# A change to a kernel

A Trainium2 kernel in raw Bass. Each change is traced through the code before it is run; then its result is given, and at the end why.

## The inputs

From the reference program:

~~~python
kernel_name = 'mk_seq_postln_d1_jaxref_r8_9aef4d'
~~~

The reference program's inputs, by name, type and shape:

~~~text
L0_attn_x: float32 [2, 2048, 128]
L0_attn_Wq: float32 [128, 512]
L0_attn_Wk: float32 [128, 512]
L0_attn_Wv: float32 [128, 128]
L0_attn_Wb: float32 [128, 4]
L0_attn_Wg: float32 [128, 128]
L0_attn_Wo: float32 [128, 128]
L0_attn_norm_w: float32 [32]
L0_ffn_gate_w: float32 [8, 128]
L0_ffn_w1: float32 [8, 128, 448]
L0_ffn_w2: float32 [8, 448, 128]
L0_ffn_w3: float32 [8, 128, 448]
~~~

## The kernel

This version passes the check below. Parts that the changes do not touch are left out, as marked.

~~~python
from contextlib import ExitStack
import numpy as np
import concourse.bass as bass
from concourse import mybir
F32 = mybir.dt.float32
BF16 = mybir.dt.bfloat16
I32 = mybir.dt.int32
U32 = mybir.dt.uint32
ALU = mybir.AluOpType
ACT = mybir.ActivationFunctionType
AX = mybir.AxisListType
P = 128
B, S, D = 2, 2048, 128
H, DK, DV = 4, 128, 32
E, F, TOPK = 8, 448, 2
# ... lines 16 to 20 left out
U = 2 * H
# ... lines 22 to 24 left out
HALF = CAP // 2
# ... lines 26 to 33 stand in the diff
        return
    eng.wait_ge(sem, value)
def apart(eng):
    eng.nop(nofuse=True)
class Link:
    def __init__(self, eng, sem):
        self.eng, self.sem, self.n, self.off = eng, sem, 0, 0
    def __call__(self, ins):
        ins.then_inc(self.sem, 1)
# ... lines 43 to 49 left out
def bc(ap, axis, n):
# ... lines 51 to 57 stand in the diff
    ad_d = nc.dram_tensor("a_diag", (U * 4, 2 * BLK), F32, kind="Internal").ap()
# ... lines 59 to 63 left out
    with ctx:
        def sb(name, shape, dt=F32):
            return ctx.enter_context(nc.sbuf_tensor(name, shape, dt))
        def sem(name):
            return ctx.enter_context(nc.semaphore(name))
        ps = ctx.enter_context(nc.psum_tensor("ps", [P, 8, 512], F32))
        ident = sb("ident", [P, P])
        strict = sb("strict", [P, P])
        upper = sb("upper", [P, P])
# ... lines 73 to 81 left out
        keep_s = sb("keep_s", [P, NP + 1])
# ... lines 83 to 94 stand in the diff
        gt = sb("gt", [P, E])
        xTs = sb("xTs", [P, 2, 2 * P])
        xk = sb("xk", [P, 2, 2, D])
        KT = sb("KT", [P, 2, H, 2 * P])
        QT = sb("QT", [P, 2, H, 2 * P])
# ... lines 100 to 108 stand in the diff
        rr = sb("rr", [P, U])
# ... lines 110 to 118 stand in the diff
        prod = sb("prod", [64, 240])
# ... lines 120 to 129 left out
        St = sb("St", [P, H * DV])
# ... lines 131 to 145 stand in the diff
        ve = sb("ve", [P, 2])
        vl = sb("vl", [P, 2])
        rstd = sb("rstd", [P, 2])
        x1 = sb("x1", [P, 2, 2, D])
        x1T = sb("x1T", [P, 2 * P])
# ... lines 151 to 194 left out
        xk_ld = [sem("xk_ld0"), sem("xk_ld1")]
        filled = sem("filled")
        freed_act = sem("freed_act")
        freed_dve = sem("freed_dve")
# ... lines 199 to 205 stand in the diff
        m32_ready = sem("m32_ready")
# ... lines 207 to 214 left out
        chain_mm = sem("chain_mm")
        r_ready = sem("r_ready")
        s_ready = sem("s_ready")
# ... lines 218 to 228 stand in the diff
        x1_ready = sem("x1_ready")
        x1_st = [sem("x1_st0"), sem("x1_st1")]
        x1T_ready = sem("x1T_ready")
# ... lines 232 to 234 left out
        slot_ready = sem("slot_ready")
        scat = [sem("scat0"), sem("scat1")]
# ... lines 237 to 257 left out
        def phase_a(eng, step, link=None, per_body=0):
# ... lines 259 to 269 left out
            step(NP - 1, 1, False, True, True)
# ... lines 271 to 277 stand in the diff
            def load_xT(r, par):
                wait(sp, filled, 12 * (r - 2) + 10)
                sp.dma_start(xTs[:, par, :], xT[:, bass.ds(r * 2 * P, 2 * P)]).then_inc(xT_ld[par], 16)
            blocks = ad_d.rearrange("b (k x) -> (b k) x", x=BLK)[:, 0:512].rearrange("b (r c) -> b r c", c=32)[:, :, 0:16]
            def step(p, par, s1, main, outq):
# ... lines 283 to 293 left out
                if main:
                    wait(sp, r1_ready, p - 1)
                    sp.dma_start(xk[:, par], x_v[:, bass.ds(p * 2, 2), :]).then_inc(xk_ld[par], 16)
                if s1:
                    sp.wait_ge(freed_dve, 4 * q + 2)
                    apart(sp)
                    for k in range(4):
                        sp.dma_start(ad_d[k::4, 0:1024].rearrange("u (r c) -> r u c", c=32),
                                     A[32 * k:32 * k + 32, 1 - par, :, 32 * k:32 * k + 32]).then_inc(a_st, 16)
# ... lines 303 to 305 left out
                if outq:
                    wait(sp, x1_ready, p)
                    sp.dma_start(x1_v[:, bass.ds(2 * p - 2, 2), :], x1[:, 1 - par]).then_inc(x1_st[1 - par], 16)
# ... lines 309 to 316 left out
            sp.wait_ge(x1_st[0], 16 * (NP // 2))
            sp.wait_ge(x1_st[1], 16 * (NP // 2))
            sp.wait_ge(scat[0], 64 * (NP // 2))
# ... lines 320 to 364 left out
        def _(pe):
            mm = nc.tensor.matmul
            fill_bank = [g % 3 for g in range(12)]
            ZB, WB, CB, OB, MB = 3, 4, 5, 6, 7
            pe.wait_ge(w_ld, W_LOADS)
            pe.wait_ge(consts_pool, 5)
            def act_free(q, n):
                wait(pe, freed_act, 8 * q + n)
            def dve_free(q, n):
                wait(pe, freed_dve, 4 * q + n)
            def kt(q, par, g):
# ... lines 376 to 384 left out
                last.then_inc(filled, 1)
            def k_tok(q, par, j):
                if j == 0:
                    dve_free(q - 1, 4)
                else:
# ... lines 390 to 410 stand in the diff
                              start=True, stop=True)
# ... lines 412 to 418 stand in the diff
                              QT[:, par, h, P * j:P * j + P], start=True, stop=True)
                last.then_inc(filled, 1)
# ... lines 421 to 466 left out
            def ks(p, par, j):
                if isinstance(p, int) and p == 0 and j == 0:
                    pe.wait_ge(consts_dve, 1)
                else:
                    pe.wait_ge(s_ready, 2 * p + j)
                for h in range(H):
# ... lines 473 to 482 stand in the diff
                    pe.wait_ge(lvl_act, 3 * p + 3)
                for h in range(H):
# ... lines 485 to 513 stand in the diff
                for j in range(2):
                    last = nc.tensor.transpose(ps[:, MB, P * j:P * j + P], x1[:, par, j, :], ident[:])
                last.then_inc(out_mm, 1)
            def logits(q):
                pe.wait_ge(x1T_ready, q + 1)
                for j in range(2):
                    last = mm(ps[:, MB, E * j:E * j + E], x1T[:, P * j:P * j + P], gt[:], start=True, stop=True)
                last.then_inc(out_mm, 1)
            def cum(q):
                pe.wait_ge(M_ready, q + 1)
                mm(ps[:, MB, 0:E], tri[:], M[:, 0, :], start=True, stop=True)
                mm(ps[:, MB, E:2 * E], tri[:], M[:, 1, :], start=True, stop=False)
                mm(ps[:, MB, E:2 * E], ones[:], M[:, 0, :], start=False, stop=True)
# ... lines 527 to 588 stand in the diff
                wait(pe, xeT_ready, 2 * n)
                for i in range(CT):
                    last = nc.tensor.transpose(ps[:, i // 4, P * (i % 4):P * (i % 4) + P], xe[:, par, i, :], ident[:])
# ... lines 592 to 612 left out
            pe.wait_ge(slot_ready, NP)
# ... lines 614 to 629 left out
        def _(act):
            link = Link(act, link_act)
            af = nc.scalar.activation
            nc.scalar.preload_act_table_set("natural_log_exp_and_others")
            fill_bank = [g % 3 for g in range(12)]
            ZB, WB, CB, OB, MB = 3, 4, 5, 6, 7
            def rsqrt(out_ap, ln_ap, in_ap):
                link(af(ln_ap, in_ap, ACT.Ln))
                return af(out_ap, ln_ap, ACT.Exp, scale=-0.5)
# ... lines 639 to 656 stand in the diff
                   ACT.Copy, scale=SCALE).then_inc(freed_act, 1)
# ... lines 658 to 670 stand in the diff
                        if g == 0:
# ... lines 672 to 679 stand in the diff
                    for k in range(4):
# ... lines 681 to 730 stand in the diff
                wait(act, h_mm, 8 * (n - 1))
                af(xeT[:, par, 0:512], ps[:, 0, :], ACT.Copy).then_inc(xeT_ready, 1)
                af(xeT[:, par, 512:CAP], ps[:, 1, 0:CAP - 512], ACT.Copy).then_inc(xeT_ready, 1)
            def gate(n, s):
                act.wait_ge(h_mm, 8 * n + s + 1)
                wait(act, h_ready, 8 * n + s - 1)
                af(hs[:, s % 2, :], ps[0:FW, 2 + s % 2, 0:HALF], ACT.Silu).then_inc(hs_ready, 1)
            def y_out(n, par):
# ... lines 739 to 741 left out
                af(ye[:, par, 4, :], ps[:, 7, 0:P], ACT.Copy).then_inc(ye_ready, 1)
# ... lines 743 to 766 left out
            with act.Fori(0, NP // 2) as i:
                link.enter(i, 2)
                for par in range(2):
                    act.wait_ge(cve_ready, 2 * i + par + 1)
                    rsqrt(rstd[:], vl[:], ve[:]).then_inc(crstd_ready, 1)
            link.leave(NP // 2)
        @block.vector
        def _(dve):
            link = Link(dve, link_dve)
            v = nc.vector
            fill_bank = [g % 3 for g in range(12)]
            ZB, WB, CB, OB, MB = 3, 4, 5, 6, 7
            for t in (TT, x64, St, carry):
                v.memset(t[:], 0.0)
# ... lines 781 to 786 stand in the diff
            link(v.tensor_scalar(pbit[:], pidx[:], 16, None, ALU.bitwise_and))
            link(v.tensor_copy(pcol[:], pbit[:]))
            link(v.tensor_scalar(high[:], pcol[:], 1.0 / 16, None, ALU.mult))
            link(v.tensor_scalar(low[:], high[:], -1.0, 1.0, ALU.mult, ALU.add))
# ... lines 791 to 793 left out
            v.tensor_copy(tri[:], upper[:])
            link(v.memset(ones[:], 1.0))
            v.tensor_copy(M[:, 0, :], tri[:, 0:E]).then_inc(consts_dve, 1)
# ... lines 797 to 814 stand in the diff
                                                op0=ALU.mult, op1=ALU.subtract))
                    v.transpose(x32[:].rearrange("p u c -> p (u c)"),
# ... lines 817 to 837 stand in the diff
                    for m in (1, 0):
                        s = slice(64 * m, 64 * m + 32)
                        last = v.tensor_scalar(TT[s, :, 64 * m + 32:64 * m + 64],
                                               ps[s, WB, 0:256].rearrange("p (u c) -> p u c", u=U), -1.0, None, ALU.mult)
                    link(last)
# ... lines 843 to 885 stand in the diff
                link(last)
                apart(dve)
                for j in range(2):
                    last = v.bn_aggr(mv[:, j, :], bst[:, j, :])
# ... lines 890 to 906 stand in the diff
            def chain_r(p, par, j):
                dve.wait_ge(chain_mm, 8 * p + 4 * j + 1)
                if j == 0:
                    dve.wait_ge(gate_ready, 2 * p + 2)
                link(v.tensor_tensor(tmp[:].rearrange("p (h d) -> p h d", h=H),
                                     ps[:, CB, 0:128].rearrange("p (h d) -> p h d", h=H),
                                     bc(c2[:, par, H * j:H * j + H], 2, DV), ALU.mult))
                v.tensor_tensor(R[:], Vp[:, par, j, :], tmp[:], ALU.subtract).then_inc(r_ready, 1)
            def chain_s(p, j):
                dve.wait_ge(chain_mm, 8 * p + 4 * j + 3)
                if j == 0:
                    v.tensor_tensor(St[:], St[:], ps[:, CB, 256:384], ALU.add).then_inc(s_ready, 1)
                else:
                    link(v.tensor_tensor(St[:], St[:], ps[:, CB, 256:384], ALU.add))
                    v.tensor_scalar(St[:], St[:], keep_s[:, bass.ds(p, 1)], None, ALU.mult).then_inc(s_ready, 1)
            def route(q):
                dve.wait_ge(out_mm, 5 * q + 4)
                link(v.tensor_copy(lg[:], ps[:, MB, 0:2 * E].rearrange("p (j e) -> p j e", j=2)))
                apart(dve)
                for j in range(2):
                    last = v.max(v8[:, j, :], lg[:, j, :])
                link(last)
                apart(dve)
                for j in range(2):
                    last = v.max_index(i8[:, j, :], v8[:, j, :], lg[:, j, :])
                v.tensor_scalar(nm[:], v8[:, :, 0], -1.0, None, ALU.mult).then_inc(nm_ready, 1)
                dve.wait_ge(nm_ready, q + 1)
                link(v.tensor_copy(idxf[:], i8[:, :, 0:TOPK]))
                link(v.tensor_tensor(oh[:].rearrange("p j k e -> p (j k) e"), bc(iota8[:], 1, 4),
                                     bc(idxf[:].rearrange("p j k -> p (j k)"), 2, E), ALU.is_equal))
                v.tensor_tensor(M[:], oh[:, :, 0, :], oh[:, :, 1, :], ALU.add).then_inc(M_ready, 1)
            def place(q, p, par):
                dve.wait_ge(out_mm, 5 * q + 5)
# ... lines 940 to 979 left out
            def combine(p, par):
# ... lines 981 to 992 left out
                moments(yb).then_inc(cve_ready, 1)
# ... lines 994 to 1014 left out
        def _(pool):
# ... lines 1016 to 1022 stand in the diff
                            pattern=[[-1, P]], channel_multiplier=1).then_inc(consts_pool, 1)
            g.affine_select(out=strict[:], in_=strict[:], compare_op=ALU.is_ge, fill=0.0, base=-1,
                            pattern=[[-1, P]], channel_multiplier=1).then_inc(consts_pool, 1)
            g.affine_select(out=upper[:], in_=upper[:], compare_op=ALU.is_ge, fill=0.0, base=0,
                            pattern=[[1, P]], channel_multiplier=-1).then_inc(consts_pool, 1)
            by16 = mask16[:].rearrange("p (b c) -> p b c", c=16)
            link(g.affine_select(out=by16, in_=by16, compare_op=ALU.is_ge, fill=0.0, base=0,
# ... lines 1030 to 1035 stand in the diff
            link(g.affine_select(out=by32, in_=by32, compare_op=ALU.is_ge, fill=0.0, base=31,
                                 pattern=[[32, 4], [0, 32]], channel_multiplier=-1))
            link(g.affine_select(out=by32, in_=by32, compare_op=ALU.is_ge, fill=0.0, base=15,
                                 pattern=[[0, 4], [-1, 32]], channel_multiplier=0))
            g.iota(pidx[:], pattern=[[0, 1]], base=0, channel_multiplier=1).then_inc(consts_pool, 1)
            g.iota(iota8[:], pattern=[[1, E]], base=0, channel_multiplier=0,
                   allow_small_or_imprecise_dtypes=True).then_inc(consts_pool, 1)
            link(g.affine_select(out=id16[:], in_=id16[:], compare_op=ALU.not_equal, fill=1.0, base=0,
                                 pattern=[[-1, 16], [1, 16]], channel_multiplier=0))
            def solve(q):
# ... lines 1046 to 1049 left out
                for j in range(15):
                    n = 15 - j
                    pr_ = prod[:, 0:n * (j + 1)].rearrange("p (i c) -> p i c", c=j + 1)
                    link(g.tensor_tensor(pr_, bc(ab[:, j + 1:, j], 2, j + 1), bc(xs[:, 0, j, 0:j + 1], 1, n), ALU.mult))
                    link(g.tensor_tensor(xs[:, 0, j + 1:, 0:j + 1], xs[:, 0, j + 1:, 0:j + 1], pr_, ALU.subtract))
# ... lines 1055 to 1072 stand in the diff
                    g.tensor_tensor(m32[:], A[:, npar], bc(mask32[:], 1, U), ALU.mult).then_inc(m32_ready, 1)
                    solve(q)
                if outq:
                    pool.wait_ge(slot_ready, p)
# ... lines 1077 to 1079 left out
                    for j in range(2):
                        for k in range(TOPK):
# ... lines 1082 to 1098 stand in the diff
                wait(pool, yo_ready, p - 1)
                apart(pool)
                for k in range(4):
                    g.indirect_dma_start(
                        out=gb[:, par, k, :], out_offset=None, in_=ys_d[:, :],
                        in_offset=bass.IndirectOffsetOnAxis(ap=gi[:, par, k:k + 1], axis=0)).then_inc(gb_ld[par], 16)
# ... lines 1105 to 1107 left out
            gather(1, 1)
# ... lines 1109 to 1115 stand in the diff
           L0_ffn_gate_w, L0_ffn_w1, L0_ffn_w2, L0_ffn_w3):
    import concourse.bacc as bacc
    from concourse.bass_utils import run_bass_kernel_spmd
    x = np.ascontiguousarray(L0_attn_x).reshape(B * S, D)
# ... lines 1120 to 1127 stand in the diff
        "w1": np.ascontiguousarray(L0_ffn_w1), "w2": np.ascontiguousarray(L0_ffn_w2),
        "w3": np.ascontiguousarray(L0_ffn_w3),
# ... lines 1130 to 1136 left out
~~~

## The check

Each version is built for the chip and then run in the instruction-level simulator with its race detector on. The run must end, and the outputs must be finite and agree with the reference within bounds. A version can fail by a data race, a semaphore race, a deadlock, NaN or inf, wrong values, a read of memory that it has not written, or a refusal by the build. The simulator fills memory that was never written with NaN and refuses most reads of bytes that still belong to an earlier tile.

## Change 1, to the kernel above

~~~diff
--- before.py
+++ after.py
@@ -26,8 +26,8 @@
 EPS = 1e-5
 SCALE = DK ** -0.5
 BLK = 16 * 32 + 16
-VW = 2 * H * DV + H
-W_LOADS = 16 * (5 + H)
+VW = H * DV + H
+W_LOADS = 16 * (6 + H)
 LOOP0, LOOP1 = 2, NP - 2
 def wait(eng, sem, value):
     if isinstance(value, int) and value <= 0:
@@ -51,7 +51,7 @@
     shape = list(ap.shape)
     shape.insert(axis, n)
     return ap.unsqueeze(axis).to_broadcast(shape)
-def build(nc, x, xT, Wq, Wk, Wvgb, Wo, norm_w, gateT, w1, w2, w3, out):
+def build(nc, x, xT, Wq, Wk, Wvb, Wg, Wo, norm_w, gateT, w1, w2, w3, out):
     xs_d = nc.dram_tensor("slots_in", (ROWS + SPARE, D), F32, kind="Internal").ap()
     ys_d = nc.dram_tensor("slots_out", (ROWS + SPARE, D), F32, kind="Internal").ap()
     x1_d = nc.dram_tensor("x1_store", (NT * P, D), F32, kind="Internal").ap()
@@ -83,12 +83,16 @@
         keep_c = sb("keep_c", [P, NP + 1])
         base = sb("base", [P, NP + 1])
         id16 = sb("id16", [64, 16, 16])
+        heads = sb("heads", [P, P])
+        eps = sb("eps", [P, 1])
+        one = sb("one", [P, 1])
         zeros = sb("zeros", [P, 8 * P])
         mask16 = sb("mask16", [P, P])
         mask32 = sb("mask32", [P, P])
         wq = sb("wq", [P, H * DK])
         wk = sb("wk", [P, H * DK])
-        wvgb = sb("wvgb", [P, VW])
+        wvb = sb("wvb", [P, VW])
+        wg = sb("wg", [P, H * DV])
         wo0 = sb("wo0", [P, D])
         wo = sb("wo", [P, D])
         nw = sb("nw", [P, 1])
@@ -100,9 +104,10 @@
         K = sb("K", [P, 2, 2, H * DK])
         A = sb("A", [P, 2, U, P])
         PT = sb("PT", [P, 2, U, P])
-        VG = sb("VG", [P, 2, 2 * H * DV])
+        V = sb("V", [P, 2, H * DV])
+        G = sb("G", [P, 2 * P])
         Vp = sb("Vp", [P, 2, 2, H * DV])
-        silu = sb("silu", [P, 2, 2, H * DV])
+        silu = sb("silu", [P, 2, 2 * P])
         c2 = sb("c2", [P, 2, U])
         ss = sb("ss", [P, U])
         ssp = sb("ssp", [P, U])
@@ -110,9 +115,12 @@
         lnk = sb("lnk", [P, U])
         rk = sb("rk", [P, U])
         br = sb("br", [P, U])
-        eg = sb("eg", [P, 2, H * DV + H])
-        gden = sb("gden", [P, 2, H * DV + H])
-        sig = sb("sig", [P, 2, H * DV + H])
+        eb = sb("eb", [P, 2, H])
+        bden = sb("bden", [P, U])
+        beta = sb("beta", [P, U])
+        eg = sb("eg", [P, 2 * P])
+        lsg = sb("lsg", [P, 2 * P])
+        sg = sb("sg", [P, 2 * P])
         junk = sb("junk", [P, U, P])
         ab = sb("ab", [64, 16, 16])
         xs = sb("xs", [64, 2, 16, 16])
@@ -131,15 +139,12 @@
         tmp = sb("tmp", [P, H * DV])
         R = sb("R", [P, H * DV])
         dl = sb("dl", [P, H * DV])
-        o = sb("o", [P, 2, H * DV])
-        osq = sb("osq", [P, 2, H * DV])
-        oss = sb("oss", [P, U])
-        oms = sb("oms", [P, U])
-        oln = sb("oln", [P, U])
-        orms = sb("orms", [P, U])
-        on = sb("on", [P, 2, H * DV])
-        og = sb("og", [P, 2, H * DV])
-        oT = sb("oT", [P, 2 * P])
+        o = sb("o", [P, 2 * P])
+        osq = sb("osq", [P, 2 * P])
+        oln = sb("oln", [P, 2 * P])
+        orms = sb("orms", [P, 2 * P])
+        on = sb("on", [P, 2 * P])
+        og = sb("og", [P, 2 * P])
         r1 = sb("r1", [P, 2, D])
         bst = sb("bst", [P, 2, 6])
         mv = sb("mv", [P, 2, 2])
@@ -199,7 +204,7 @@
         ssp_ready = sem("ssp_ready")
         rk_ready = sem("rk_ready")
         br_ready = sem("br_ready")
-        sig_ready = sem("sig_ready")
+        sg_ready = sem("sg_ready")
         gate_ready = sem("gate_ready")
         a_st = sem("a_st")
         ab_ld = sem("ab_ld")
@@ -218,11 +223,9 @@
         d_ready = sem("d_ready")
         o_ready = sem("o_ready")
         osq_ready = sem("osq_ready")
-        oms_ready = sem("oms_ready")
         orms_ready = sem("orms_ready")
         og_ready = sem("og_ready")
         out_mm = sem("out_mm")
-        oT_ready = sem("oT_ready")
         r1_ready = sem("r1_ready")
         ve_ready = sem("ve_ready")
         rstd_ready = sem("rstd_ready")
@@ -271,7 +274,7 @@
             step(NP, 0, False, False, True)
         @block.sync
         def _(sp):
-            for dst, src in ((wk, Wk), (wvgb, Wvgb), (wq, Wq), (wo0, Wo), (gt, gateT)):
+            for dst, src in ((wk, Wk), (wvb, Wvb), (wg, Wg), (wq, Wq), (wo0, Wo), (gt, gateT)):
                 sp.dma_start(dst[:], src[:, :]).then_inc(w_ld, 16)
             for h in range(H):
                 sp.dma_start(nw[h * DV:(h + 1) * DV, :], norm_w.rearrange("(d o) -> d o", o=1)).then_inc(w_ld, 16)
@@ -390,21 +393,23 @@
                     act_free(q, 1)
                 mm(ps[:, fill_bank[2 + j], :], xTs[:, par, P * j:P * j + P], wk[:, :],
                    start=True, stop=True).then_inc(filled, 1)
-            def vgb(q, par, j):
-                act_free(q, 2 + j)
-                mm(ps[:, fill_bank[4 + j], 0:VW], xTs[:, par, P * j:P * j + P], wvgb[:, :],
-                   start=True, stop=True).then_inc(filled, 1)
+            def vb(q, par):
+                act_free(q, 2)
+                for j in range(2):
+                    last = mm(ps[:, fill_bank[4], VW * j:VW * j + VW], xTs[:, par, P * j:P * j + P], wvb[:],
+                              start=True, stop=True)
+                last.then_inc(filled, 1)
             def kk(q, par, j):
-                act_free(q, 4 + j)
+                act_free(q, 3 + j)
                 for h in range(H):
                     kc = KT[:, par, h, P * j:P * j + P]
-                    last = mm(ps[:, fill_bank[6 + j], P * h:P * h + P], kc, kc, start=True, stop=True)
+                    last = mm(ps[:, fill_bank[5 + j], P * h:P * h + P], kc, kc, start=True, stop=True)
                 last.then_inc(filled, 1)
+            def gate_t(q, par):
+                act_free(q, 5)
+                mm(ps[:, fill_bank[7], 0:2 * P], wg[:], xTs[:, par, :], start=True, stop=True).then_inc(filled, 1)
             def qt(q, par, g):
-                if g == 0:
-                    act_free(q, 6)
-                else:
-                    dve_free(q, 1)
+                dve_free(q, 1 + g)
                 for k in range(2):
                     h = 2 * g + k
                     last = mm(ps[:, fill_bank[8 + g], 256 * k:256 * k + 256], wq[:, DK * h:DK * h + DK], xTs[:, par, :],
@@ -412,7 +417,6 @@
                 last.then_inc(filled, 1)
             def kq(q, par, j):
                 if j == 0:
-                    dve_free(q, 2)
                     act_free(q, 8)
                 for h in range(H):
                     last = mm(ps[:, fill_bank[10 + j], P * h:P * h + P], KT[:, par, h, P * j:P * j + P],
@@ -473,10 +477,12 @@
                     last = mm(ps[:, CB, 32 * h:32 * h + 32], KT[:, par, h, P * j:P * j + P], St[:, 32 * h:32 * h + 32],
                               start=True, stop=True)
                 last.then_inc(chain_mm, 1)
-                wait(pe, o_ready, 2 * p + j)
+            def qs(p, par, j):
+                if j == 0:
+                    wait(pe, o_ready, p)
                 for h in range(H):
-                    mm(ps[:, OB, 32 * h:32 * h + 32], QT[:, par, h, P * j:P * j + P], St[:, 32 * h:32 * h + 32],
-                       start=(h == 0), stop=False, skip_group_check=True)
+                    mm(ps[32 * h:32 * h + 32, OB, P * j:P * j + P], St[:, 32 * h:32 * h + 32],
+                       QT[:, par, h, P * j:P * j + P], start=True, stop=False, skip_group_check=True)
             def t_r(p, j):
                 pe.wait_ge(r_ready, 2 * p + j + 1)
                 if j == 0:
@@ -485,29 +491,29 @@
                     last = mm(ps[:, CB, 128 + 32 * h:160 + 32 * h], TT[:, H * j + h, :], R[:, 32 * h:32 * h + 32],
                               start=True, stop=True)
                 last.then_inc(chain_mm, 1)
-            def p_d(p, par, j):
+            def k_d(p, par, j):
                 pe.wait_ge(d_ready, 2 * p + j + 1)
                 for h in range(H):
                     last = mm(ps[:, CB, 256 + 32 * h:288 + 32 * h], K[:, par, j, DK * h:DK * h + DK],
                               dl[:, 32 * h:32 * h + 32], start=True, stop=True)
                 last.then_inc(chain_mm, 1)
+            def p_d(p, par, j):
                 if j == 0:
                     pe.wait_ge(freed_dve, 4 * p + 4)
                 for h in range(H):
-                    last = mm(ps[:, OB, 32 * h:32 * h + 32], PT[:, par, H * j + h, :], dl[:, 32 * h:32 * h + 32],
-                              start=False, stop=(h == H - 1), skip_group_check=True)
+                    last = mm(ps[32 * h:32 * h + 32, OB, P * j:P * j + P],
+                              dl[:, 32 * h:32 * h + 32], PT[:, par, H * j + h, :],
+                              start=False, stop=True, skip_group_check=True)
                 last.then_inc(chain_mm, 1)
-            def o_t(q):
+            def o_sums(q):
+                pe.wait_ge(osq_ready, q + 1)
+                wait(pe, slot_ready, q)
+                mm(ps[:, MB, 0:2 * P], heads[:], osq[:], start=True, stop=True).then_inc(out_mm, 1)
+            def o_proj(q):
                 pe.wait_ge(og_ready, q + 1)
-                wait(pe, slot_ready, q)
-                for j in range(2):
-                    last = nc.tensor.transpose(ps[:, MB, P * j:P * j + P], og[:, j, :], ident[:])
-                last.then_inc(out_mm, 1)
-            def o_proj(q):
-                pe.wait_ge(oT_ready, q + 1)
                 pe.wait_ge(wo_ready, 1)
                 for j in range(2):
-                    last = mm(ps[:, MB, P * j:P * j + P], oT[:, P * j:P * j + P], wo[:], start=True, stop=True)
+                    last = mm(ps[:, MB, P * j:P * j + P], og[:, P * j:P * j + P], wo[:], start=True, stop=True)
                 last.then_inc(out_mm, 1)
             def x1_t(q, par):
                 pe.wait_ge(x1_ready, q + 1)
@@ -527,62 +533,66 @@
                 mm(ps[:, MB, 2 * E:3 * E], ones[:], M[:, 0, :], start=True, stop=False)
                 mm(ps[:, MB, 2 * E:3 * E], ones[:], M[:, 1, :], start=False, stop=True).then_inc(out_mm, 1)
             def step(p, par, s1, main, outq):
-                q, npar = p + 1, 1 - par
+                q, npar, o_ = p + 1, 1 - par, p - 1
+                if outq:
+                    ks(o_, npar, 1)
                 if s1:
                     kt(q, npar, 0)
+                if outq:
+                    qs(o_, npar, 1)
+                if s1:
                     kt(q, npar, 1)
+                if outq:
+                    t_r(o_, 1)
+                if s1:
+                    k_tok(q, npar, 0)
+                if outq:
+                    k_d(o_, npar, 1)
+                    p_d(o_, npar, 1)
+                if s1:
+                    k_tok(q, npar, 1)
+                    vb(q, npar)
+                    kk(q, npar, 0)
+                    kk(q, npar, 1)
+                if outq:
+                    o_sums(o_)
                 if main:
                     z_32(p)
                 if s1:
-                    k_tok(q, npar, 0)
-                    k_tok(q, npar, 1)
+                    gate_t(q, npar)
                 if main:
                     w_32(p)
                 if s1:
-                    vgb(q, npar, 0)
-                if outq:
-                    o_t(p - 1)
+                    qt(q, npar, 0)
                 if main:
                     z_64(p, par)
-                if s1:
-                    vgb(q, npar, 1)
+                if outq:
+                    o_proj(o_)
+                if s1:
+                    qt(q, npar, 1)
                 if main:
                     w_64(p)
                 if s1:
-                    kk(q, npar, 0)
-                if outq:
-                    o_proj(p - 1)
+                    kq(q, npar, 0)
                 if main:
                     z_128(p, par)
-                if s1:
-                    kk(q, npar, 1)
+                if outq:
+                    x1_t(o_, npar)
+                if s1:
+                    kq(q, npar, 1)
                 if main:
                     w_128(p)
                 if outq:
-                    x1_t(p - 1, npar)
-                if s1:
-                    qt(q, npar, 0)
+                    logits(o_)
                 if main:
                     ks(p, par, 0)
-                if s1:
-                    qt(q, npar, 1)
-                if main:
+                    qs(p, par, 0)
                     t_r(p, 0)
                 if outq:
-                    logits(p - 1)
-                if main:
+                    cum(o_)
+                if main:
+                    k_d(p, par, 0)
                     p_d(p, par, 0)
-                    ks(p, par, 1)
-                if s1:
-                    kq(q, npar, 0)
-                if main:
-                    t_r(p, 1)
-                if outq:
-                    cum(p - 1)
-                if s1:
-                    kq(q, npar, 1)
-                if main:
-                    p_d(p, par, 1)
             phase_a(pe, step)
             def flip(n, par):
                 pe.wait_ge(xe_ld[par], 8 * n + 16 - 8 * par)
@@ -639,18 +649,27 @@
             def k_out(q, par, j):
                 act.wait_ge(filled, 12 * q + 3 + j)
                 if j == 0:
-                    wait(act, chain_mm, 8 * (q - 1))
+                    wait(act, chain_mm, 8 * (q - 2) + 7)
                     wait(act, br_ready, q)
                 af(K[:, par, j, :], ps[:, fill_bank[2 + j], :], ACT.Copy)
                 for h in range(H):
                     last = af(junk[:, H * j + h, :], ps[:, fill_bank[2 + j], DK * h:DK * h + DK], ACT.Square,
                               accum_out=ss[:, H * j + h:H * j + h + 1])
                 last.then_inc(freed_act, 1)
-            def vg_out(q, j):
-                act.wait_ge(filled, 12 * q + 5 + j)
+            def vb_out(q):
+                act.wait_ge(filled, 12 * q + 5)
                 wait(act, gate_ready, 2 * q)
-                af(eg[:, j, :], ps[:, fill_bank[4 + j], H * DV:VW], ACT.Exp, scale=-1.0)
-                af(VG[:, j, :], ps[:, fill_bank[4 + j], 0:2 * H * DV], ACT.Copy).then_inc(freed_act, 1)
+                both = ps[:, fill_bank[4], 0:2 * VW].rearrange("p (j c) -> p j c", j=2)
+                af(eb[:], both[:, :, H * DV:], ACT.Exp, scale=-1.0)
+                af(V[:], both[:, :, 0:H * DV], ACT.Copy).then_inc(freed_act, 1)
+            def g_out(q):
+                act.wait_ge(filled, 12 * q + 8)
+                af(G[:], ps[:, fill_bank[7], 0:2 * P], ACT.Copy)
+                ins = af(eg[:], ps[:, fill_bank[7], 0:2 * P], ACT.Exp, scale=-1.0)
+                ins.then_inc(freed_act, 1)
+                act.wait_ge(freed_act, 8 * q + 6)
+                link(af(lsg[:], eg[:], ACT.Ln, bias=one[:]))
+                af(sg[:], lsg[:], ACT.Exp, scale=-1.0).then_inc(sg_ready, 1)
             def q_out(q, par, g):
                 act.wait_ge(filled, 12 * q + 9 + g)
                 af(QT[:, par, 2 * g:2 * g + 2, :], ps[:, fill_bank[8 + g], :].rearrange("p (h t) -> p h t", h=2),
@@ -658,13 +677,12 @@
             def delta(p, j):
                 act.wait_ge(chain_mm, 8 * p + 4 * j + 2)
                 af(dl[:], ps[:, CB, 128:256], ACT.Copy).then_inc(d_ready, 1)
-            def o_out(p, j):
-                act.wait_ge(chain_mm, 8 * p + 4 * j + 4)
-                if j == 0:
-                    wait(act, og_ready, p)
-                af(o[:, j, :], ps[:, OB, 0:H * DV], ACT.Copy).then_inc(o_ready, 1)
+            def o_out(p, par):
+                act.wait_ge(chain_mm, 8 * p + 8)
+                wait(act, og_ready, p)
+                af(o[:], ps[:, OB, 0:2 * P], ACT.Copy).then_inc(o_ready, 1)
             def step(p, par, s1, main, outq):
-                q, npar = p + 1, 1 - par
+                q, npar, o_ = p + 1, 1 - par, p - 1
                 if s1:
                     for g in range(2):
                         act.wait_ge(filled, 12 * q + g + 1)
@@ -672,8 +690,23 @@
                             wait(act, chain_mm, 8 * (q - 2) + 5)
                         af(KT[:, npar, 2 * g:2 * g + 2, :], ps[:, fill_bank[g], :].rearrange("p (h t) -> p h t", h=2),
                            ACT.Copy).then_inc(freed_act, 1)
+                if outq:
+                    delta(o_, 1)
+                if s1:
                     k_out(q, npar, 0)
+                if outq:
+                    o_out(o_, npar)
+                if s1:
                     k_out(q, npar, 1)
+                    vb_out(q)
+                    act.wait_ge(ssp_ready, q + 1)
+                    rsqrt(rk[:], lnk[:], ssp[:]).then_inc(rk_ready, 1)
+                if outq:
+                    act.wait_ge(out_mm, 5 * o_ + 1)
+                    link(af(oln[:], ps[:, MB, 0:2 * P], ACT.Ln, scale=1.0 / DV, bias=eps[:]))
+                    af(orms[:], oln[:], ACT.Exp, scale=-0.5).then_inc(orms_ready, 1)
+                if s1:
+                    g_out(q)
                 if main:
                     act.wait_ge(lvl_dve, 4 * p + 2)
                     wait(act, chain_mm, 8 * (p - 1) + 6)
@@ -681,50 +714,34 @@
                         s = slice(32 * k, 32 * k + 32)
                         last = af(TT[s, :, 32 * k:32 * k + 32], x32T[s, :, :], ACT.Copy)
                     last.then_inc(lvl_act, 1)
-                if s1:
-                    vg_out(q, 0)
-                if outq:
-                    act.wait_ge(out_mm, 5 * (p - 1) + 1)
-                    af(oT[:], ps[:, MB, 0:256], ACT.Copy).then_inc(oT_ready, 1)
-                if s1:
-                    act.wait_ge(ssp_ready, q + 1)
-                    rsqrt(rk[:], lnk[:], ssp[:]).then_inc(rk_ready, 1)
-                    vg_out(q, 1)
-                if main:
                     wait(act, lvl_mm, 6 * p)
                     for k in range(2):
                         s = slice(32 * k, 32 * k + 32)
                         last = af(x64[s, :, 32 * k:32 * k + 32], x32[s, :, :], ACT.Copy)
                     last.then_inc(x64_diag, 1)
+                if s1:
+                    q_out(q, npar, 0)
+                    q_out(q, npar, 1)
+                if outq:
+                    act.wait_ge(ve_ready, p)
+                    rsqrt(rstd[:], vl[:], ve[:]).then_inc(rstd_ready, 1)
                 if main:
                     act.wait_ge(lvl_mm, 6 * p + 5)
                     af(z128[:], ps[0:64, ZB, :].rearrange("p (u c) -> p u c", u=U), ACT.Copy).then_inc(lvl_act, 1)
                 if outq:
-                    act.wait_ge(ve_ready, p)
-                    rsqrt(rstd[:], vl[:], ve[:]).then_inc(rstd_ready, 1)
+                    act.wait_ge(out_mm, 5 * o_ + 3)
+                    af(x1T[:], ps[:, MB, 0:256], ACT.Copy).then_inc(x1T_ready, 1)
                 if main:
                     act.wait_ge(lvl_mm, 6 * p + 6)
                     af(TT[0:64, :, 64:128], ps[0:64, WB, :].rearrange("p (u c) -> p u c", u=U), ACT.Copy,
                        scale=-1.0).then_inc(lvl_act, 1)
-                if outq:
-                    act.wait_ge(out_mm, 5 * (p - 1) + 3)
-                    af(x1T[:], ps[:, MB, 0:256], ACT.Copy).then_inc(x1T_ready, 1)
-                if s1:
-                    q_out(q, npar, 0)
-                    q_out(q, npar, 1)
-                if main:
-                    delta(p, 0)
-                    o_out(p, 0)
                 if outq:
                     act.wait_ge(nm_ready, p)
                     for j in range(2):
                         last = af(e8[:, j, :], v8[:, j, :], ACT.Exp, bias=nm[:, j:j + 1], accum_out=es[:, j:j + 1])
                     last.then_inc(e8_ready, 1)
                 if main:
-                    delta(p, 1)
-                    o_out(p, 1)
-                    act.wait_ge(oms_ready, p + 1)
-                    rsqrt(orms[:], oln[:], oms[:]).then_inc(orms_ready, 1)
+                    delta(p, 0)
             phase_a(act, step, link, ACT_LINKS)
             def turn(n, par):
                 act.wait_ge(xeT_mm, n + 1)
@@ -781,6 +798,8 @@
             for t, at in ((keep_s, PB - 1), (keep_c, PB)):
                 link(v.memset(t[:], 1.0))
                 v.memset(t[:, at:at + 1], 0.0)
+            v.memset(eps[:], EPS)
+            v.memset(one[:], 1.0)
             link(v.memset(base[:], -1.0))
             v.memset(base[:, PB + 1:], float(E * CAP - 1))
             dve.wait_ge(consts_pool, 6)
@@ -797,18 +816,32 @@
             dve.wait_ge(w_ld, W_LOADS)
             v.tensor_scalar(wo[:], wo0[:], nw[:], None, ALU.mult).then_inc(wo_ready, 1)
             def step(p, par, s1, main, outq):
-                q, npar = p + 1, 1 - par
+                q, npar, o_ = p + 1, 1 - par, p - 1
+                if outq:
+                    chain_r(o_, npar, 1)
+                    chain_s(o_, 1)
                 if main:
                     dve.wait_ge(xi_ld, 16 * p + 16)
                     v.tensor_tensor(x16d[:].rearrange("p u (b c) -> p u b c", c=16), bc(xi[:, 0], 2, 8),
                                     bc(mask16[:].rearrange("p (b c) -> p b c", c=16), 1, U), ALU.mult)
                     v.tensor_scalar(x32T[:, :, 0:16], xi[:, 1], low[:], None, ALU.mult).then_inc(prep, 1)
+                if s1:
+                    dve.wait_ge(freed_act, 8 * q + 4)
+                    v.tensor_scalar(ssp[:], ss[:], 1e-12, None, ALU.add).then_inc(ssp_ready, 1)
+                    dve.wait_ge(ssp_ready, q + 1)
+                    v.reciprocal(rr[:], ssp[:])
+                    dve.wait_ge(freed_act, 8 * q + 5)
+                    link(v.tensor_scalar(bden[:], eb[:].rearrange("p j h -> p (j h)"), 1.0, None, ALU.add))
+                    link(v.reciprocal(beta[:], bden[:]))
+                    v.tensor_tensor(c2[:, npar, :], beta[:], rr[:], ALU.mult)
+                    dve.wait_ge(rk_ready, q + 1)
+                    v.tensor_tensor(br[:], beta[:], rk[:], ALU.mult).then_inc(br_ready, 1)
+                    dve.wait_ge(br_ready, q + 1)
+                    lower(q, npar, 0)
+                    lower(q, npar, 1)
+                if main:
                     dve.wait_ge(lvl_mm, 6 * p + 1)
                     v.tensor_copy(z32[:], ps[:, ZB, 0:128].rearrange("p (u c) -> p u c", u=U)).then_inc(lvl_dve, 1)
-                if s1:
-                    dve.wait_ge(freed_act, 8 * q + 4)
-                    v.tensor_scalar(ssp[:], ss[:], 1e-12, None, ALU.add).then_inc(ssp_ready, 1)
-                if main:
                     dve.wait_ge(lvl_mm, 6 * p + 2)
                     link(v.scalar_tensor_tensor(out=x32T[:, :, 16:32], in0=xi[:, 1], scalar=high[:],
                                                 in1=ps[:, WB, 0:128].rearrange("p (u c) -> p u c", u=U),
@@ -817,21 +850,13 @@
                                 x32T[:].rearrange("p u c -> p (u c)")).then_inc(lvl_dve, 1)
                     dve.wait_ge(lvl_mm, 6 * p + 3)
                     v.tensor_copy(z64[:], ps[:, ZB, 0:256].rearrange("p (u c) -> p u c", u=U)).then_inc(lvl_dve, 1)
-                if s1:
-                    dve.wait_ge(ssp_ready, q + 1)
-                    v.reciprocal(rr[:], ssp[:])
-                    dve.wait_ge(freed_act, 8 * q + 6)
-                    link(v.tensor_scalar(gden[:], eg[:], 1.0, None, ALU.add))
-                    wait(dve, gate_ready, 2 * q)
-                    v.reciprocal(sig[:], gden[:]).then_inc(sig_ready, 1)
-                    dve.wait_ge(sig_ready, q + 1)
-                    beta = sig[:, :, H * DV:]
-                    v.tensor_tensor(c2[:, npar, :].rearrange("p (j h) -> p j h", h=H), beta,
-                                    rr[:].rearrange("p (j h) -> p j h", h=H), ALU.mult)
-                    dve.wait_ge(rk_ready, q + 1)
-                    v.tensor_tensor(br[:].rearrange("p (j h) -> p j h", h=H), beta,
-                                    rk[:].rearrange("p (j h) -> p j h", h=H), ALU.mult).then_inc(br_ready, 1)
-                    dve.wait_ge(br_ready, q + 1)
+                if outq:
+                    dve.wait_ge(out_mm, 5 * o_ + 2)
+                    dve.wait_ge(xk_ld[npar], 8 * o_ + 16 - 8 * npar)
+                    v.tensor_tensor(r1[:], ps[:, MB, 0:256].rearrange("p (j d) -> p j d", j=2), xk[:, npar],
+                                    ALU.add).then_inc(r1_ready, 1)
+                    dve.wait_ge(r1_ready, p)
+                    moments(r1).then_inc(ve_ready, 1)
                 if main:
                     dve.wait_ge(lvl_mm, 6 * p + 4)
                     dve.wait_ge(lvl_act, 3 * p + 1)
@@ -843,43 +868,25 @@
                     for u in range(U):
                         last = v.transpose(x64[32:64, u, 0:32], TT[0:32, u, 32:64])
                     last.then_inc(lvl_dve, 1)
-                if s1:
-                    lower(q, npar, 0)
-                if outq:
-                    dve.wait_ge(out_mm, 5 * (p - 1) + 2)
-                    dve.wait_ge(xk_ld[npar], 8 * (p - 1) + 16 - 8 * npar)
-                    v.tensor_tensor(r1[:], ps[:, MB, 0:256].rearrange("p (j d) -> p j d", j=2), xk[:, npar],
-                                    ALU.add).then_inc(r1_ready, 1)
-                    dve.wait_ge(r1_ready, p)
-                    moments(r1).then_inc(ve_ready, 1)
-                if s1:
-                    lower(q, npar, 1)
                 if outq:
                     dve.wait_ge(rstd_ready, p)
-                    wait(dve, x1_st[npar], 8 * (p - 1) - 8 * npar)
-                    wait(dve, scat[npar], 4 * (8 * (p - 1) - 8 * npar))
+                    wait(dve, x1_st[npar], 8 * o_ - 8 * npar)
+                    wait(dve, scat[npar], 4 * (8 * o_ - 8 * npar))
                     for j in range(2):
                         last = v.tensor_scalar(x1[:, npar, j, :], r1[:, j, :], mv[:, j, 0:1], rstd[:, j:j + 1],
                                                ALU.subtract, ALU.mult)
                     last.then_inc(x1_ready, 1)
-                if main:
-                    chain_r(p, par, 0)
-                    chain_s(p, 0)
-                if outq:
-                    route(p - 1)
-                if main:
-                    chain_r(p, par, 1)
                 if s1:
                     masked_q(q, npar, 0)
                     masked_q(q, npar, 1)
-                if main:
-                    chain_s(p, 1)
-                if outq:
-                    place(p - 1, p, npar)
-                if main:
-                    dve.wait_ge(osq_ready, p + 1)
-                    link(v.tensor_reduce(oss[:], osq[:].rearrange("p j (h d) -> p (j h) d", h=H), AX.X, ALU.add))
-                    v.tensor_scalar(oms[:], oss[:], 1.0 / DV, EPS, ALU.mult, ALU.add).then_inc(oms_ready, 1)
+                if outq:
+                    route(o_)
+                if main:
+                    chain_r(p, par, 0)
+                if outq:
+                    place(o_, p, npar)
+                if main:
+                    chain_s(p, 0)
             def moments(src):
                 for j in range(2):
                     last = v.bn_stats(bst[:, j, :], src[:, j, :])
@@ -890,17 +897,19 @@
                 link(last)
                 return v.tensor_scalar(ve[:], mv[:, :, 1], EPS, None, ALU.add)
             def lower(q, par, j):
-                dve.wait_ge(filled, 12 * q + 7 + j)
+                dve.wait_ge(filled, 12 * q + 6 + j)
                 if j == 0:
                     wait(dve, a_st, 64 * q)
                     wait(dve, m32_ready, q - 1)
                 for h in range(H):
-                    last = v.scalar_tensor_tensor(out=A[:, par, H * j + h, :], in0=ps[:, fill_bank[6 + j], P * h:P * h + P],
+                    last = v.scalar_tensor_tensor(out=A[:, par, H * j + h, :], in0=ps[:, fill_bank[5 + j], P * h:P * h + P],
                                                   scalar=c2[:, par, H * j + h:H * j + h + 1], in1=strict[:],
                                                   op0=ALU.mult, op1=ALU.mult)
                 last.then_inc(freed_dve, 1)
             def masked_q(q, par, j):
                 dve.wait_ge(filled, 12 * q + 11 + j)
+                if j == 0:
+                    wait(dve, chain_mm, 8 * (q - 2) + 8)
                 v.tensor_tensor(PT[:, par, H * j:H * j + H, :],
                                 ps[:, fill_bank[10 + j], :].rearrange("p (h t) -> p h t", h=H),
                                 bc(upper[:], 1, H), ALU.mult).then_inc(freed_dve, 1)
@@ -1016,7 +1025,8 @@
             link = Link(pool, link_pool)
             g = nc.gpsimd
             g.memset(zeros[:], 0.0).then_inc(consts_pool, 1)
-            for t, fill in ((ident, 0.0), (strict, 1.0), (upper, 1.0), (id16, 0.0), (mask16, 1.0), (mask32, 1.0)):
+            for t, fill in ((ident, 0.0), (strict, 1.0), (upper, 1.0), (id16, 0.0), (mask16, 1.0), (mask32, 1.0),
+                            (heads, 1.0)):
                 last = g.memset(t[:], fill)
             link(last)
             g.affine_select(out=ident[:], in_=ident[:], compare_op=ALU.not_equal, fill=1.0, base=0,
@@ -1030,6 +1040,11 @@
                                  pattern=[[-16, 8], [0, 16]], channel_multiplier=1))
             link(g.affine_select(out=by16, in_=by16, compare_op=ALU.is_ge, fill=0.0, base=15,
                                  pattern=[[16, 8], [0, 16]], channel_multiplier=-1))
+            by_head = heads[:].rearrange("p (b c) -> p b c", c=DV)
+            link(g.affine_select(out=by_head, in_=by_head, compare_op=ALU.is_ge, fill=0.0, base=0,
+                                 pattern=[[-DV, H], [0, DV]], channel_multiplier=1))
+            link(g.affine_select(out=by_head, in_=by_head, compare_op=ALU.is_ge, fill=0.0, base=DV - 1,
+                                 pattern=[[DV, H], [0, DV]], channel_multiplier=-1))
             by32 = mask32[:].rearrange("p (b c) -> p b c", c=32)
             link(g.affine_select(out=by32, in_=by32, compare_op=ALU.is_ge, fill=0.0, base=-16,
                                  pattern=[[-32, 4], [0, 32]], channel_multiplier=1))
@@ -1055,18 +1070,14 @@
                 apart(pool)
                 g.tensor_copy(xs[:, 1], xs[:, 0].rearrange("p r c -> p c r")).then_inc(solved, 1)
             def step(p, par, s1, main, outq):
-                q, npar = p + 1, 1 - par
-                if s1:
-                    pool.wait_ge(sig_ready, q + 1)
-                    wait(pool, og_ready, q - 1)
-                    g.tensor_tensor(silu[:, npar], VG[:, :, H * DV:], sig[:, :, 0:H * DV], ALU.mult).then_inc(gate_ready, 1)
-                    pool.wait_ge(br_ready, q + 1)
-                    wait(pool, r_ready, 2 * (q - 1))
-                    for j in range(2):
-                        last = g.tensor_tensor(Vp[:, npar, j, :].rearrange("p (h d) -> p h d", h=H),
-                                               VG[:, j, 0:H * DV].rearrange("p (h d) -> p h d", h=H),
-                                               bc(br[:, H * j:H * j + H], 2, DV), ALU.mult)
-                    last.then_inc(gate_ready, 1)
+                q, npar, o_ = p + 1, 1 - par, p - 1
+                if outq:
+                    pool.wait_ge(o_ready, p)
+                    g.tensor_tensor(osq[:], o[:], o[:], ALU.mult).then_inc(osq_ready, 1)
+                    pool.wait_ge(orms_ready, p)
+                    link(g.tensor_tensor(on[:], o[:], orms[:], ALU.mult))
+                    wait(pool, out_mm, 5 * (o_ - 1) + 2)
+                    g.tensor_tensor(og[:], on[:], silu[:, npar], ALU.mult).then_inc(og_ready, 1)
                 if s1:
                     pool.wait_ge(freed_dve, 4 * q + 2)
                     wait(pool, lvl_mm, 6 * p + 1)
@@ -1082,17 +1093,16 @@
                             g.indirect_dma_start(
                                 out=xs_d[:, :], out_offset=bass.IndirectOffsetOnAxis(ap=slot[:, npar, 2 * j + k:2 * j + k + 1], axis=0),
                                 in_=x1[:, npar, j, :], in_offset=None).then_inc(scat[npar], 16)
-                if main:
-                    pool.wait_ge(o_ready, 2 * p + 2)
-                    g.tensor_tensor(osq[:], o[:], o[:], ALU.mult).then_inc(osq_ready, 1)
-                    pool.wait_ge(orms_ready, p + 1)
+                if s1:
+                    pool.wait_ge(sg_ready, q + 1)
+                    g.tensor_tensor(silu[:, npar], G[:], sg[:], ALU.mult).then_inc(gate_ready, 1)
+                    pool.wait_ge(br_ready, q + 1)
+                    wait(pool, r_ready, 2 * (q - 1))
                     for j in range(2):
-                        last = g.tensor_tensor(on[:, j, :].rearrange("p (h d) -> p h d", h=H),
-                                               o[:, j, :].rearrange("p (h d) -> p h d", h=H),
-                                               bc(orms[:, H * j:H * j + H], 2, DV), ALU.mult)
-                    link(last)
-                    wait(pool, out_mm, 5 * (p - 1) + 1)
-                    g.tensor_tensor(og[:], on[:], silu[:, par], ALU.mult).then_inc(og_ready, 1)
+                        last = g.tensor_tensor(Vp[:, npar, j, :].rearrange("p (h d) -> p h d", h=H),
+                                               V[:, j, :].rearrange("p (h d) -> p h d", h=H),
+                                               bc(br[:, H * j:H * j + H], 2, DV), ALU.mult)
+                    last.then_inc(gate_ready, 1)
             phase_a(pool, step, link, POOL_LINKS)
             def gather(p, par):
                 pool.wait_ge(gi_ready, p + 1)
@@ -1109,7 +1119,7 @@
             with pool.Fori(1, NP // 2) as i:
                 for par in range(2):
                     gather(2 * i + par, par)
-ACT_LINKS = 6
+ACT_LINKS = 8
 DVE_LINKS = 44
 POOL_LINKS = 64
 def kernel(L0_attn_x, L0_attn_Wq, L0_attn_Wk, L0_attn_Wv, L0_attn_Wb, L0_attn_Wg, L0_attn_Wo, L0_attn_norm_w,
@@ -1120,8 +1130,8 @@
     arrays = {
         "x": x, "xT": np.ascontiguousarray(x.T),
         "Wq": np.ascontiguousarray(L0_attn_Wq), "Wk": np.ascontiguousarray(L0_attn_Wk),
-        "Wvgb": np.ascontiguousarray(np.concatenate(
-            [np.asarray(L0_attn_Wv), np.asarray(L0_attn_Wg), np.asarray(L0_attn_Wb)], axis=1)),
+        "Wvb": np.ascontiguousarray(np.concatenate([np.asarray(L0_attn_Wv), np.asarray(L0_attn_Wb)], axis=1)),
+        "Wg": np.ascontiguousarray(L0_attn_Wg),
         "Wo": np.ascontiguousarray(L0_attn_Wo),
         "norm_w": np.ascontiguousarray(L0_attn_norm_w),
         "gateT": np.ascontiguousarray(np.asarray(L0_ffn_gate_w).T),
~~~

### Trace

1. Hunks in order.
- `VW` falls from 260 to 132; `W_LOADS` rises to 160; `Wvgb` splits into `wvb` and `wg`.
- New SBUF: `heads`, `eps`, `one`, `V`, `G`, `eb`, `bden`, `beta`, `lsg`, `sg`; `o`, `osq`, `oln`, `orms`, `on`, `og` become [128, 256]; `oT` goes.
- Semaphores: `sg_ready` replaces `sig_ready`; `oms_ready` and `oT_ready` go.
- PE: fills 4 to 7 become `vb`, `kk` 0, `kk` 1, `gate_t`; `qs` and `p_d` write OB transposed, head h at partitions 32h; `o_sums` replaces `o_t`; the j=1 chain of pair p moves into step p+1.
- ACT: `vb_out`, `g_out`, one `o_out` per pair; `ACT_LINKS` 8.
- DVE: chain j=1 first, `beta` path, new wait in `masked_q`.
- Pool: `heads` built; `osq`/`on`/`og` move to `outq`; `silu`/`Vp` move to the end.

2. Counts. `w_ld`: six weights plus four `nw` loads give 10 × 16 = 160. `filled` per q: kt 2, k_tok 2, vb 1, kk 2, gate_t 1, qt 2, kq 2 = 12. `freed_act`: KT copies 1, 2; `k_out` 3, 4; `vb_out` 5; `g_out` 6; `q_out` 7, 8. `chain_mm` per pair: ks, t_r, k_d, p_d, twice = 8; `out_mm`: o_sums, o_proj, x1_t, logits, cum = 5. ACT links per step were 3 (rk, rstd, orms), now 4 (rk, oln, lsg, rstd); two steps per body give 6 and 8. DVE loses the `gden` and `oss` links and gains `bden` and `beta`: 44 stands. Pool keeps one link on `on`. All constants agree.

3. Fill banks, `g % 3`. Fill 4 (bank 1) follows fill 1, freed by `freed_act` 2: `act_free(q, 2)`. Fills 5, 6 follow fills 2, 3: `act_free(q, 3 + j)`. Fill 7 (bank 1) follows fill 4: `act_free(q, 5)`. Fills 8, 9 follow `kk`, read by `lower`: `dve_free(q, 1 + g)`. Fill 10 (bank 1) follows fill 7, read by `g_out` (6); `act_free(q, 8)` covers it, and fill 11 too. Can `kt(q, npar, 0)`, now after `ks(o_, npar, 1)`, hit fill 9's reader? Its waits are in lines 376 to 384, left out; fills 9 and 10 keep their readers `q_out` and `masked_q`.

4. OB accumulation. `qs` writes `ps[32h:32h+32, OB, 128j:128j+128]`, M=32, with `start=True` per head. The Trainium skill, PSUM — Partial Sum Buffer, states that such a start clears the bits of the whole bank on the written quadrants only, and leaves data. Heads are separate quadrants. Order on PE: qs(p,0), p_d(p,0), then next step qs(p,1), p_d(p,1). Group j=0 is complete before the j=1 start clears its bits; its data stays. `o_out` reads 0:256 after `chain_mm` 8p+8, both halves written. qs(p+1,0) waits `o_ready` p+1, the copy of pair p. Start partitions 0/32/64/96 are listed column positions; all four share row tile 0. No group loses its partial sum.

5. `St` and parity. `qs` reads `St` without an increment; `chain_s(p, j)` writes after `chain_mm` 8p+4j+3, raised by `k_d`, a later matmul, and matmuls complete in program order. In step p with q−2 = o_, `KT[:, npar]`, `K[:, npar]`, `PT[:, npar]`, `QT[:, npar]` still serve pair o_:
- KT copy waits 8(q−2)+5 = ks(o_,1). p=1: 5.
- `k_out` waits 8(q−2)+7 = k_d(o_,1).
- `masked_q` waits 8(q−2)+8 = p_d(o_,1).
- `q_out` waits `filled` 12q+9, after qs(o_,1) on PE.
- `c2[:, npar]` is rewritten on DVE after `chain_r(o_, npar, 1)`, whose read of it is linked.
- `TT` copy waits 8(p−1)+6 = t_r(o_,1).
Each overwrite follows its last reader.

6. Bank CB. ks(o_,1) waits `s_ready` 2o_+1, from chain_s(o_,0), the last DVE reader; `delta(o_,0)` finished before k_d(o_,0). t_r waits `r_ready`, k_d waits `d_ready`. ks(p,0) waits `s_ready` 2p = 2o_+2, from chain_s(o_,1). `dl` is rewritten by `delta` after 8p+4j+2, which follows the earlier `p_d`. The bank changes hands cleanly.

7. Bank MB. `o_sums(o_)` waits `osq_ready` and `slot_ready` o_ (place of o_−1). ACT's Ln reads after `out_mm` 5o_+1. `o_proj` waits `og_ready`, which follows `orms_ready`, which follows the linked Ln. `r1` reads after 5o_+2; `x1_t` waits `x1_ready`. `og` rewrite waits 5(o_−1)+2; `osq` rewrite follows `orms_ready` of the previous pair; `o` rewrite waits `og_ready` o_. `orms` for o_ follows `o_out(o_)` on ACT, behind that same wait. Closed.

8. Single buffers. `vb_out(q)` waits `gate_ready` 2q, Pool's `Vp(q−1)` at the end of step p−1, so `V` is free; `G` and `sg` were read by the `silu` instruction before it, and `g_out` follows on ACT. Is `silu(q)` reading a finished `G`? `sg_ready` comes after `act.wait_ge(freed_act, 8q+6)` on the later `eg` instruction of the FIFO queue. `eb(q)`: `k_out` waited `br_ready` q, after `bden(q−1)`. `eb` read waits `freed_act` 8q+5. `br(q)` against `Vp(q−1)`: DVE waited 8q+5, behind `gate_ready` 2q. `beta` to `c2` is linked; `rr` is followed by two linked instructions. `silu[:, npar]` is read by og(o_) early in Pool's step and rewritten at its end, with linked `solve` instructions between. `Vp[:, npar]` waits `r_ready` 2p = chain_r(o_,1).

9. New constants. `eps`, `one`: DVE memsets before linked instructions; ACT first reads `one` after `ssp_ready` from DVE. `heads`: two linked selects keep 0 ≤ p−32b ≤ 31, before the iotas that raise `consts_pool`; `o_sums` follows Pool's `osq_ready`.

10. Deadlock, middle step. PE ks(o_,1) → DVE chain_r → t_r → ACT `delta` (after KT copies, fills 0, 1 issued before t_r) → k_d, p_d. k_tok 0 needs `dve_free(q−1, 4)`, previous step. ACT `o_out` → Pool `osq` → `o_sums`; before it kk 0, 1 need `freed_act` 3, 4, reached. ACT rk waits `ssp_ready`; DVE reaches it after `xi_ld`, fed by solve(p) of step p−1. Pool `og` → `solve(q)` needs `lower`, needing `rk_ready`, raised before ACT's Ln. z_32, w_32 precede qt 0; DVE `z32` follows `lower`. o_proj follows z_64, which precedes DVE's `r1`; z_64 needs `lvl_dve` 2. w_64 needs `z64`. ACT's TT/x64 copies are placed after `g_out` (fill 7, issued earlier), all before `q_out`. kq 0 needs `q_out` 1 after qt 1. z_128 needs DVE's transposes after `moments`. ACT's rstd precedes `z128`; `ve_ready` needs only o_proj. x1_t, logits, route, ks(p,0), chain_r(p,0) needing `gate_ready` 2p+2 from step p−1. Pool waits `slot_ready` p before `silu(q)`; place precedes chain_s(p,0) and needs, of PE, only `cum`. In the last step (NP, outq only) the j=1 chain closes without `main`. The exact waits of z_32 to w_128 (lines 421 to 466) and SP lines 283 to 293 are left out. No cycle shows.

11. Values. qs gives (Q·S)ᵀ; p_d gives dlᵀ·PT, the transpose of the old PTᵀ·dl. `heads`ᵀ·osq sums 32 rows per head; Ln with scale 1/32, bias eps, Exp −0.5 is the rms factor. `gate_t` gives Gᵀ; exp(−ln(1+e^−g)) is the sigmoid. `og` is [feature, token], the lhsT `oT` was. Host `Wvb` has 128+4 columns; `both` splits 264 as 2×132. Pool touches no PSUM.

12. Weighing. No fault is established. The riskiest access is the OB bank, with quadrant-wide starts across two steps, closed by PE order and `wait(pe, o_ready, p)`; next is `silu[:, npar]`, ordered only through Pool's own stream. The version is expected to pass.

Verdict before the run: it passes the check (chance of passing: 66 in 100).

### Result

The version passed the check.

## Why change 1 passed

A near version failed with a data race:

~~~text
PsumBankConflict: PSUM bank conflict (core 0): DVE READ(ps) and the earlier PE WRITE(ps) both use PSUM bank 0, partitions 0-31, and nothing orders them: the earlier instruction is PE instruction #16 and engine DVE is only synchronized with PE instructions through #12.
Prior Instruction I-523 :  PE Matmult out=[dt.float32@ps_set+384:[[4096, 128], [1, 128]]] in=[dt.float32@KT_set+896:[[2048, 128], [1, 128]], dt.float32@KT_set+896:[[2048, 128], [1, 128]]] start_tensor_calc=True stop_tensor_calc=True tile_size=(128, 128) tile_position=(0, 0)  update:S[filled]++1
[cut]
~~~

From that version to this one:

~~~diff
--- before.py
+++ after.py
@@ -480,7 +480,7 @@
             def qs(p, par, j):
                 if j == 0:
-                    wait(pe, o_ready, p - 1)
+                    wait(pe, o_ready, p)
                 for h in range(H):
-                    mm(ps[32 * h:32 * h + 32, OB, 256 * par + P * j:256 * par + P * j + P], St[:, 32 * h:32 * h + 32],
+                    mm(ps[32 * h:32 * h + 32, OB, P * j:P * j + P], St[:, 32 * h:32 * h + 32],
                        QT[:, par, h, P * j:P * j + P], start=True, stop=False, skip_group_check=True)
             def t_r(p, j):
@@ -502,5 +502,5 @@
                     pe.wait_ge(freed_dve, 4 * p + 4)
                 for h in range(H):
-                    last = mm(ps[32 * h:32 * h + 32, OB, 256 * par + P * j:256 * par + P * j + P],
+                    last = mm(ps[32 * h:32 * h + 32, OB, P * j:P * j + P],
                               dl[:, 32 * h:32 * h + 32], PT[:, par, H * j + h, :],
                               start=False, stop=True, skip_group_check=True)
@@ -681,5 +681,5 @@
                 act.wait_ge(chain_mm, 8 * p + 8)
                 wait(act, og_ready, p)
-                af(o[:], ps[:, OB, 256 * par:256 * par + 256], ACT.Copy).then_inc(o_ready, 1)
+                af(o[:], ps[:, OB, 0:2 * P], ACT.Copy).then_inc(o_ready, 1)
             def step(p, par, s1, main, outq):
                 q, npar, o_ = p + 1, 1 - par, p - 1
@@ -903,5 +903,5 @@
                     wait(dve, m32_ready, q - 1)
                 for h in range(H):
-                    last = v.scalar_tensor_tensor(out=A[:, par, H * j + h, :], in0=ps[:, fill_bank[6 + j], P * h:P * h + P],
+                    last = v.scalar_tensor_tensor(out=A[:, par, H * j + h, :], in0=ps[:, fill_bank[5 + j], P * h:P * h + P],
                                                   scalar=c2[:, par, H * j + h:H * j + h + 1], in1=strict[:],
                                                   op0=ALU.mult, op1=ALU.mult)
~~~

The change moves `kk` one fill earlier, so its writer, wait and reader must shift together. `kk` writes `fill_bank[5 + j]`: bank 2 (raising `filled` to 12q+6), then bank 0 (12q+7). `lower` waits `12 * q + 6 + j` and reads `fill_bank[5 + j]`, so each read follows its own write.

The near version had the new wait but kept `fill_bank[6 + j]`. For j=0 it waited for 6 and read bank 0, which `kk` j=1 writes and signals only at 7. The message fits. I-523 has `KT_set+896` as both operands (3 × 256 + 128: h=3, j=1) and output offset 384 in bank 0. DVE is ordered through #12, four matmuls short of #16, which is the j=1 group. The message does not name the DVE reader, but the line in `lower` is the only DVE line that differs between the two versions, so the reader is `lower(q, npar, 0)`; the low instruction numbers point to q=0. The other differing lines turn OB from two alternating halves into one; OB is bank 6, so they do not concern the bank 0 of the message. In the kernel before the change, `fill_bank[6 + j]` was protected by the wait `12 * q + 7 + j`.

The rule comes from the message and agrees with the Trainium skill, PSUM — Partial Sum Buffer: two engines must not touch one bank and quadrant unordered. On trn2 such accesses raise a collision error when they overlap in time, and readers then mostly get wrong data. A chip run of either version: not run.

The trace in hindsight. The forecast was right, but the line that the near version broke was never tested. Step 1 omits the `lower` hunk. Step 3 checks when the `kk` banks may be refilled, not that `lower`'s wait (12q+6+j) matches its bank (`5 + j`). The counts in steps 2, 3 and 5 hold on recount.

Step 10 is false at "`ve_ready` needs only o_proj": `r1` also waits `xk_ld[npar]`. Step 12 is false at "ordered only through Pool's own stream": before it rewrites `silu[:, npar]`, Pool waits `slot_ready` p. If `place(o_)` raises that count, as step 7 has it (the line is left out), it does so after its wait for `cum(o_)`, which follows `o_proj(o_)` and its wait for `og_ready`.

Steps 3 and 10 rested on left-out lines: the `kt` waits, what z_64, w_64 and z_128 need, the source of `xi_ld`, and `place` needing "only `cum`". The pass settles the OB accumulation and the `silu` order for the simulator alone.

To carry over. When a change renumbers fills in a rotating PSUM bank schedule, tabulate for every fill the bank written, the `filled` count raised, and each reader's wait and bank index. Check the read-after-write side as well as the refill side.
